# A change to a kernel

A Trainium2 kernel in raw Bass. Each change is traced through the code before it is run; then its result is given, and at the end why.

## The inputs

From the reference program:

~~~python
kernel_name = 'mk_xattn_seq_d2_seqx_r4_9b0c7c'
~~~

The reference program's inputs, by name, type and shape:

~~~text
x: float32 [16, 256, 256]
ctx_1024: float32 [16, 77, 256]
mask_BxS_ff1: float32 [16, 256]
L0_xattn_sa_wq: float32 [256, 256]
L0_xattn_sa_wk: float32 [256, 256]
L0_xattn_sa_wv: float32 [256, 256]
L0_xattn_sa_wo: float32 [256, 256]
L0_xattn_ca_wq: float32 [256, 256]
L0_xattn_ca_wk: float32 [256, 256]
L0_xattn_ca_wv: float32 [256, 256]
L0_xattn_ca_wo: float32 [256, 256]
L0_xattn_ff_w1: float32 [1024, 256]
L0_xattn_ff_b1: float32 [1024]
L0_xattn_ff_w2: float32 [256, 1024]
L0_xattn_ff_b2: float32 [256]
L0_xattn_ln1_g: float32 [256]
L0_xattn_ln1_b: float32 [256]
L0_xattn_ln2_g: float32 [256]
L0_xattn_ln2_b: float32 [256]
L0_xattn_ln3_g: float32 [256]
L0_xattn_ln3_b: float32 [256]
L1_xattn_Wq: float32 [256, 256]
L1_xattn_bq: float32 [256]
L1_xattn_Wk: float32 [256, 256]
L1_xattn_bk: float32 [256]
L1_xattn_Wv: float32 [256, 256]
L1_xattn_bv: float32 [256]
L1_xattn_Wg: float32 [512, 256]
L1_xattn_bg: float32 [256]
~~~

## The kernel

This version passes the check below. Parts that the changes do not touch are left out, as marked.

~~~python
from contextlib import ExitStack
import concourse.bass as bass
from concourse import mybir
F32 = mybir.dt.float32
F32R = mybir.dt.float32r
BF16 = mybir.dt.bfloat16
I32 = mybir.dt.int32
ACT = mybir.ActivationFunctionType
ALU = mybir.AluOpType
AX = mybir.AxisListType
P = 128
B = 16
S = 256
SC = 77
D = 256
H = 16
DH = D // H
F = 1024
KT = D // P
QT = S // P
NT = B * QT
FT = F // P
CT = B * SC
G = 4
SCALE = 1.0 / 16.0
MASK = -1e10
EPS = 1e-6
TINY = 1e-30
ROOT_BITS, ROOT_SLOPE, ROOT_SHIFT = float(0x5F1FFFF9), -0.703952253, 2.38924456 * 0.703952253
TERMS = [(0, 0), (0, 1), (0, 2), (1, 0), (1, 1), (2, 0)]
NTERM = len(TERMS)
# ... lines 32 to 37 stand in the diff
def f32(ap):
    return ap.bitcast(F32)
def atleast(eng, s, v):
    if not (isinstance(v, int) and v <= 0):
        eng.wait_ge(s, v)
class Sems:
    def __init__(self, nc):
        self.nc, self.held, self.n = nc, [], 0
    def stage(self, fn, *args, **kw):
        made = fn(self.nc, *args, **kw)
        self.nc.clear_and_free_semaphores(self.held)
        self.nc.all_engine_barrier()
        self.held = []
        return made
    def __call__(self, name):
        self.n += 1
        self.held.append(self.nc.alloc_semaphore(f"{name}_{self.n}"))
        return self.held[-1]
def placed(nc, ctx, t, name, shape, ty):
    t.place[name] = -(-nc.sbuf_base // 32) * 32
    return ctx.enter_context(nc.sbuf_tensor(name, shape, ty))
# ... lines 59 to 64 left out
def causal_head(nc, ctx, t):
    sb = lambda n, s, ty: placed(nc, ctx, t, "a_" + n, s, ty)
    t.xh = [sb(f"xh{i}", [P, KT, S], F32R) for i in range(2)]
    t.xl = [sb(f"xl{i}", [P, KT, S], F32R) for i in range(2)]
    t.parts = [sb(f"parts{i}", [P, 2, 3, KT, S], BF16) for i in range(2)]
    t.rest = sb("rest", [P, 2 * KT, S], F32)
    t.first_stack = [sb(n, [KX, H, S], BF16) for n in ("sq0", "sk0")]
    made = lambda n: ctx.enter_context(nc.semaphore("a_" + n))
    t.stacked = [made(f"stacked{i}") for i in range(NSTK)]
    t.s_xh, t.s_xl, t.s_qk, t.s_p1, t.s_r1, t.s_p2, t.s_p3 = (made(n) for n in ("xh", "xl", "qk", "p1", "r1", "p2", "p3"))
# ... lines 75 to 80 left out
def context_products(nc, ctx, sem, t, a, sw, d):
    sb = lambda n, s, ty: ctx.enter_context(nc.sbuf_tensor("x_" + n, s, ty))
    ps = lambda n: ctx.enter_context(nc.psum_tensor("x_" + n, [P, 512], F32))
    A = lambda n: a["L0_xattn_" + n]
    NC = len(CCH)
# ... lines 86 to 89 left out
    names = ("cwk", "wkT", "wvT", "wg2", "cwv", "wv", "wqT", "wg1", "swq", "swk", "swv", "swo")
    raw = {n: spare(KT * CT + KT * D * i, D) if i < 11 else sb("raw_" + n, [P, KT, D], F32)[:] for i, n in enumerate(names)}
    cf = spare(0, CT)
    ch, cl = sb("ctx_high", [P, KT, CT], F32R), sb("ctx_low", [P, KT, CT], F32R)
    cwk = [sb(f"cwk{i}", [P, KT, D], F32R) for i in range(2)]
# ... lines 95 to 98 left out
    parts = sb("parts", [P, 3, B, KT, SC], BF16)
# ... lines 100 to 102 left out
    at = lambda n, s, ty, place, off=0: nc.alloc_sbuf_tensor_at("x_" + n, s, ty, offset=t.place[place] + off)
# ... lines 104 to 109 left out
    cb0 = sb("cb0", [1, 1], F32)
    at_res = lambda n, s, ty, words: nc.alloc_sbuf_tensor_at("x_" + n, s, ty, offset=t.place["res"] + 4 * words)
    cbf, cb = at_res("cbf", [1, CT], F32, KT * CT + KT * D), at_res("cb", [1, B, 2, SCE], F32R, 0)
    kps, tps, fps = [ps(f"k{i}") for i in range(2)], [ps(f"t{i}") for i in range(2)], [ps(f"f{i}") for i in range(2)]
    vps, vec = ps("v"), ps("vec")
    w_loaded = {n: sem("xw_" + n) for n in raw}
    small, c_loaded = sem("x_small"), [sem("x_ctx") for _ in range(NC)]
    names = ("pads", "ch", "cl", "wh", "wl", "k", "kp1", "kr", "kp2", "kp3", "wkq", "wkqh", "wkql", "a", "ah", "al", "w2", "w2h", "w2l", "wqg",
             "wqgh", "wqgl", "vec", "colv", "rowa", "rowb", "rowh", "rowl", "cb", "cbf", "cbh", "cbl", "vv", "vvc", "vs", "vsc")
    (s_pads, s_ch, s_cl, s_wh, s_wl, s_k, s_kp1, s_kr, s_kp2, s_kp3, s_wkq, s_wkqh, s_wkql, s_a, s_ah, s_al, s_w2, s_w2h, s_w2l, s_wqg,
     s_wqgh, s_wqgl, s_vec, s_colv, s_rowa, s_rowb, s_rowh, s_rowl, s_cb, s_cbf, s_cbh, s_cbl, s_vv, s_vvc, s_vs,
     s_vsc) = (sem("x_" + n) for n in names)
    k_stored, a_stored, g_stored, row_stored, cb_stored = (sem("x_stored_" + n) for n in ("k", "a", "g", "row", "cb"))
    split = [("cwk", cwk[0][:], cwk[1][:], 1.0), ("swq", sw[0][0][:], sw[0][1][:], SCALE), ("swk", sw[1][0][:], sw[1][1][:], 1.0),
             ("cwv", cwv[0][:], cwv[1][:], 1.0), ("wv", wvv[0][:, :, 0:D], wvv[1][:, :, 0:D], 1.0), ("swv", sw[2][0][:], sw[2][1][:], 1.0),
             ("swo", sw[3][0][:], sw[3][1][:], 1.0)]
    lay = lambda w: w.rearrange("(k p) c -> p k c", p=P)
    two = lambda v: v[:].rearrange("p (k s) -> p k s", k=KT)
    byb = lambda v, c0, cn: v[:, c0:c0 + cn].rearrange("p (b s) -> p b s", s=SC)
    with nc.Block() as block:
# ... lines 130 to 135 stand in the diff
                         ("swk", A("sa_wk")), ("swv", A("sa_wv")), ("swo", A("sa_wo"))):
                sp.dma_start(raw[n], lay(w)).then_inc(w_loaded[n], 16)
            for i in range(2):
                sp.dma_start(t.x[i][:], a["xT"][i].rearrange("(k p) s -> p k s", p=P)).then_inc(t.x_loaded[i], 16)
            for n, v in t.rows.items():
                sp.dma_start(v[:], A(n).partition_broadcast(P)).then_inc(small, 16)
# ... lines 142 to 156 stand in the diff
            sp.wait_ge(s_pads, 2)
            sp.dma_start(d.cb, f32(cb[:].rearrange("o b x s -> o (b x s)"))).then_inc(cb_stored, 16)
            sp.wait_ge(s_wqgl, 1)
            sp.dma_start(d.wqg, f32(wqg[:].rearrange("p x k c -> p (x k c)"))).then_inc(g_stored, 16)
            for i in range(NTOK):
                r = rows_of(i)
                sp.wait_ge(s_vvc, i + 1)
                sp.dma_start(d.vv[i * P:i * P + r], vv[i % NRING][0:r]).then_inc(t.value_stored[i % NRING], 16)
                sp.wait_ge(s_vsc, i + 1)
                sp.dma_start(d.vc[i * P:i * P + r], vs[i % NRING][0:r]).then_inc(t.value_stored[i % NRING], 16)
            for v in (k_stored, a_stored, g_stored, row_stored, cb_stored):
                sp.wait_ge(v, 16)
            sp.wait_ge(small, 16 * (len(t.rows) + len(t.cols) + 1 + 2))
        @block.tensor
        def _(pe):
            mt = nc.tensor.matmul
            def plain(out, a_, b_, start=True, stop=True):
                for kt in range(KT):
                    last = mt(out, a_(kt), b_(kt), start=start and kt == 0, stop=stop and kt == KT - 1, skip_group_check=True)
                return last
            def square(f, left, right):
                for ot in range(KT):
                    last = plain(fps[f][:, ot * D:(ot + 1) * D], lambda kt: raw[left][:, kt, ot * P:(ot + 1) * P], lambda kt: raw[right][:, kt, :])
                return last
# ... lines 181 to 186 stand in the diff
                if n == 0:
                    pe.wait_ge(s_wl, 1)
                if ot == 0:
                    pe.wait_ge(s_cl, c + 1)
# ... lines 191 to 199 stand in the diff
                plain(vec[:, ot:ot + 1], lambda kt: raw["wqT"][:, kt, ot * P:(ot + 1) * P], lambda kt: bk[:, kt:kt + 1])
                plain(vec[:, 2 + ot:3 + ot], lambda kt: raw["wkT"][:, kt, ot * P:(ot + 1) * P], lambda kt: bq[:, kt:kt + 1])
            plain(vec[0:1, 4:5], lambda kt: bq[:, kt:kt + 1], lambda kt: bk[:, kt:kt + 1])
            pe.wait_ge(w_loaded["wg1"], 16)
            plain(vec[0:1, D:2 * D], lambda kt: bv[:, kt:kt + 1], lambda kt: raw["wg2"][:, kt, :], stop=False)
            plain(vec[0:1, D:2 * D], lambda kt: bq[:, kt:kt + 1], lambda kt: raw["wg1"][:, kt, :], start=False).then_inc(s_vec, 1)
            def project_qk(c):
                pe.wait_ge(t.s_xl, c + 1)
                atleast(pe, t.s_r1, 2 * c)
                for i in range(2 * KT):
                    w, ot = divmod(i, KT)
                    last = mm3(nc.tensor, tps[w][:, ot * S:(ot + 1) * S], lambda x, kt: sw[w][x][:, kt, ot * P:(ot + 1) * P],
                               lambda y, kt: (t.xh, t.xl)[y][c][:, kt, :], range(KT))
                last.then_inc(t.s_qk, 2)
            pe.wait_ge(s_wl, 3)
            project_qk(0)
            pe.wait_ge(s_wkql, 1)
            for n in range(KT * NC):
                ot, c = divmod(n, NC)
                c0, cn = CCH[c]
                if n == NC:
                    project_qk(1)
                if n < 2:
                    pe.wait_ge(s_kr, KT * NC - 1 + n)
                atleast(pe, s_al, n - 1)
                mm3(nc.tensor, kps[n % 2][:, 0:cn], lambda x, kt: wkq[x][:, kt, ot * P:(ot + 1) * P],
                    lambda y, kt: (ch, cl)[y][:, kt, c0:c0 + cn], range(KT)).then_inc(s_a, 1)
            pe.wait_ge(s_colv, 1)
            for c, (c0, cn) in enumerate(CCH):
                if c < 2:
                    pe.wait_ge(s_al, KT * NC - 1 + c)
                atleast(pe, s_cbf, c - 1)
                plain(kps[c % 2][0:1, 0:cn], lambda kt: colv[:, 2 + kt:3 + kt], lambda kt: cf[:, kt, c0:c0 + cn]).then_inc(s_cb, 1)
            square(0, "wqT", "wg1").then_inc(s_wqg, 1)
            pe.wait_ge(s_w2l, 1)
            pe.wait_ge(s_wl, 5)
            pe.wait_ge(t.s_r1, 2 * EARLY)
            for i in range(NTOK):
                r = rows_of(i)
                tok = slice(i * P, i * P + r)
                atleast(pe, s_vvc, i - 1)
                mm3(nc.tensor, tps[i % 2][0:r, :], lambda x, kt: (ch, cl)[x][:, kt, tok], lambda y, kt: wvv[y][:, kt, :], range(KT)).then_inc(s_vv, 1)
                atleast(pe, s_vsc, i)
                mm3(nc.tensor, vps[0:r, 0:D], lambda x, kt: (ch, cl)[x][:, kt, tok], lambda y, kt: cwv[y][:, kt, :],
# ... lines 244 to 250 stand in the diff
            def weight_high(i):
                n, hi, lo, s = split[i]
                act.wait_ge(w_loaded[n], 16)
                nc.scalar.activation(hi, raw[n], ACT.Copy, scale=s).then_inc(s_wh, 1)
            def x_high(c):
                act.wait_ge(t.x_loaded[c], 16)
                nc.scalar.activation(t.xh[c][:], t.x[c][:], ACT.Copy).then_inc(t.s_xh, 1)
            def part_one(c):
                act.wait_ge(t.s_qk, 2 * (c + 1))
                for w in range(2):
                    last = nc.scalar.activation(t.parts[c][:, w, 0, :, :], two(tps[w]), ACT.Copy)
                last.then_inc(t.s_p1, 2)
            weight_high(0)
            for c, (c0, cn) in enumerate(CCH):
                act.wait_ge(c_loaded[c], 16)
                nc.scalar.activation(ch[:, :, c0:c0 + cn], cf[:, :, c0:c0 + cn], ACT.Copy).then_inc(s_ch, 1)
            for n in range(KT * NC):
                ot, c = divmod(n, NC)
                c0, cn = CCH[c]
                act.wait_ge(s_k, n + 1)
                nc.scalar.activation(parts[:, 0, c0 // SC:(c0 + cn) // SC, ot, :], byb(kps[n % 2], 0, cn), ACT.Copy).then_inc(s_kp1, 1)
                act.wait_ge(s_kr, n + 1)
# ... lines 273 to 279 stand in the diff
            act.wait_ge(s_w2, 1)
            nc.scalar.activation(wvv[0][:, :, D:2 * D], two(fps[1]), ACT.Copy).then_inc(s_w2h, 1)
            x_high(1)
            weight_high(3)
            weight_high(4)
            part_one(0)
            act.wait_ge(s_colv, 1)
            for n in range(KT * NC):
                ot, c = divmod(n, NC)
                c0, cn = CCH[c]
                act.wait_ge(s_a, n + 1)
                nc.scalar.activation(fold[:, c0 // SC:(c0 + cn) // SC, 0, ot, 0:SC], byb(kps[n % 2], 0, cn), ACT.Identity,
# ... lines 292 to 299 stand in the diff
                nc.scalar.activation(cb[:, c0 // SC:(c0 + cn) // SC, 0, 0:SC], byb(cbf, c0, cn), ACT.Copy).then_inc(s_cbh, 1)
            act.wait_ge(s_rowb, 1)
            nc.scalar.activation(row[:, 0, :], rowf[:], ACT.Copy).then_inc(s_rowh, 1)
            act.wait_ge(s_wqg, 1)
            nc.scalar.activation(wqg[:, 0, :, :], two(fps[0]), ACT.Copy).then_inc(s_wqgh, 1)
            for i in range(NTOK):
                r = rows_of(i)
                act.wait_ge(s_vv, i + 1)
                atleast(act, t.value_stored[i % NRING], 16 * 2 * (i // NRING))
                nc.scalar.activation(vv[i % NRING][0:r], tps[i % 2][0:r, :], ACT.Copy).then_inc(s_vvc, 1)
                if 5 + i < len(split):
                    weight_high(5 + i)
                if i == 1:
                    act.wait_ge(s_al, KT * NC)
                    act.wait_ge(s_pads, 1)
                    act.dma_start(d.fold.rearrange("p b x -> p (b x)"), f32(fold[:].rearrange("p b x k s -> p (b x k s)"))).then_inc(a_stored, 16)
        @block.vector
        def _(dve):
            def weight_low(i):
# ... lines 319 to 324 stand in the diff
                nc.vector.tensor_tensor(cl[:, :, c0:c0 + cn], cf[:, :, c0:c0 + cn], f32(ch[:, :, c0:c0 + cn]), ALU.subtract).then_inc(s_cl, 1)
            for n in range(KT * NC):
                ot, c = divmod(n, NC)
                c0, cn = CCH[c]
                dve.wait_ge(s_kp1, n + 1)
                atleast(dve, s_kp3, n - 1)
                nc.vector.tensor_tensor(byb(rest[n % 2], 0, cn), byb(kps[n % 2], 0, cn), parts[:, 0, c0 // SC:(c0 + cn) // SC, ot, :],
                                        ALU.subtract).then_inc(s_kr, 1)
                if n in (3, 4):
                    weight_low(n - 2)
            dve.wait_ge(s_wkqh, 1)
            nc.vector.scalar_tensor_tensor(wkq[1][:], two(fps[0]), SCALE, f32(wkq[0][:]), ALU.mult, ALU.subtract).then_inc(s_wkql, 1)
            dve.wait_ge(s_vec, 1)
            nc.vector.tensor_scalar(colv[:, 0:2], vec[:, 0:2], SCALE, None, ALU.mult)
            nc.vector.tensor_scalar(cb0[:], vec[0:1, 4:5], 1.0, None, ALU.mult)
            nc.vector.tensor_scalar(colv[:, 2:4], vec[:, 2:4], 1.0, None, ALU.mult).then_inc(s_colv, 1)
            nc.vector.tensor_copy(rowf[:, 0:D], bvr[:])
            nc.vector.tensor_tensor(rowf[:, D:2 * D], vec[0:1, D:2 * D], bgr[:], ALU.add).then_inc(s_rowb, 1)
            dve.wait_ge(s_w2h, 1)
            nc.vector.tensor_tensor(wvv[1][:, :, D:2 * D], two(fps[1]), f32(wvv[0][:, :, D:2 * D]), ALU.subtract).then_inc(s_w2l, 1)
            weight_low(3)
            weight_low(4)
            def remainder(c):
                dve.wait_ge(t.s_p1, 2 * (c + 1))
                atleast(dve, t.s_p3, c)
                for w in range(2):
                    last = nc.vector.tensor_tensor(t.rest[:, w * KT:(w + 1) * KT, :], two(tps[w]), t.parts[c][:, w, 0, :, :], ALU.subtract)
                last.then_inc(t.s_r1, 2)
            remainder(0)
            for n in range(KT * NC):
                ot, c = divmod(n, NC)
                c0, cn = CCH[c]
                dve.wait_ge(s_ah, n + 1)
                nc.vector.scalar_tensor_tensor(fold[:, c0 // SC:(c0 + cn) // SC, 1, ot, 0:SC], byb(kps[n % 2], 0, cn), colv[:, ot:ot + 1],
                                               f32(fold[:, c0 // SC:(c0 + cn) // SC, 0, ot, 0:SC]), ALU.add, ALU.subtract).then_inc(s_al, 1)
                if n == NC:
                    remainder(1)
            for c, (c0, cn) in enumerate(CCH):
                dve.wait_ge(s_cb, c + 1)
                nc.vector.tensor_scalar(cbf[:, c0:c0 + cn], kps[c % 2][0:1, 0:cn], cb0[:], SCALE, ALU.add, ALU.mult).then_inc(s_cbf, 1)
            for c, (c0, cn) in enumerate(CCH):
                dve.wait_ge(s_cbh, c + 1)
                nc.vector.tensor_tensor(cb[:, c0 // SC:(c0 + cn) // SC, 1, 0:SC], byb(cbf, c0, cn), f32(cb[:, c0 // SC:(c0 + cn) // SC, 0, 0:SC]),
                                        ALU.subtract).then_inc(s_cbl, 1)
            dve.wait_ge(s_rowh, 1)
            nc.vector.tensor_tensor(row[:, 1, :], rowf[:], f32(row[:, 0, :]), ALU.subtract).then_inc(s_rowl, 1)
            dve.wait_ge(s_wqgh, 1)
            nc.vector.tensor_tensor(wqg[:, 1, :, :], two(fps[0]), f32(wqg[:, 0, :, :]), ALU.subtract).then_inc(s_wqgl, 1)
            for i in range(NTOK):
                r = rows_of(i)
                dve.wait_ge(s_vs, i + 1)
                atleast(dve, t.value_stored[i % NRING], 16 * 2 * (i // NRING))
                nc.vector.tensor_copy(vs[i % NRING][0:r], vps[0:r, 0:D]).then_inc(s_vsc, 1)
                if 5 + i < len(split):
                    weight_low(5 + i)
        @block.gpsimd
        def _(pool):
            nc.gpsimd.memset(f32(fold[:, :, :, :, SC:SCE]), 0.0).then_inc(s_pads, 1)
            nc.gpsimd.memset(t.ident[:], 0.0).then_inc(const_zeroed, 1)
            nc.gpsimd.memset(t.identb[:], 0.0).then_inc(const_zeroed, 1)
            nc.gpsimd.memset(t.maskb[:], 0.0).then_inc(const_zeroed, 1)
            pool.wait_ge(const_zeroed, 3)
            for m in (t.ident, t.identb):
                nc.gpsimd.affine_select(out=m[:], in_=m[:], compare_op=ALU.not_equal, fill=1.0, base=0,
# ... lines 389 to 403 stand in the diff
            def part_three(c):
# ... lines 405 to 411 stand in the diff
            part_two(1)
            part_three(1)
            pool.wait_ge(s_cb, NC)
            nc.gpsimd.memset(f32(cb[:, :, :, SC:SCE]), 0.0).then_inc(s_pads, 1)
# ... lines 416 to 422 stand in the diff
    ST_LAG, EXP_LAG, SEL_LAG, AV_LAG = 20, 21, 22, 25
    CST_LAG, CAV_LAG, UP_LAG = 11, 13, 44
    groups = [range(0, 6), range(6, 11), range(11, 16)]
    CAUSAL, CROSS, GATED = 0, 1, 2
    ND, GV, LONE_H, LONE_XO = 3, 4, 9, 11
    x = t.x
    xh, xl, parts, rest = t.xh, t.xl, t.parts, t.rest
    sq, sk = ([first] + [sb(f"{n}{i}", [KX, H, S], BF16) for i in range(1, NSTK)] for first, n in zip(t.first_stack, ("sq", "sk")))
    vpad = [sb(f"vpad{i}", [P, QT, H, 2 * DH], F32) for i in range(NVP)]
    nm = [sb(f"nm{i}", [P, P], F32) for i in range(2)]
    mT = [sb(f"mT{i}", [64, P], BF16) for i in range(2)]
    pT = [sb(f"pT{i}", [P, 512], F32) for i in range(NPT)]
    tr = [sb(f"tr{i}", [P, 512], F32) for i in range(2)]
    rc = [sb(f"rc{i}", [P, 16], F32) for i in range(2)]
    on = [sb(f"on{i}", [P, 8, 2, DH], F32) for i in range(2)]
    o = [sb(f"o{i}", [P, KT, S], F32) for i in range(2)]
    oh, ol = sb("oh", [P, KT, S], F32R), sb("ol", [P, KT, S], F32R)
    stat, stat2, stat3 = (sb(n, [P, 6], F32) for n in ("stat", "stat2", "stat3"))
    v2, y2, q2, w2_ = (sb(n, [P, QT], F32)[:] for n in ("var2", "root2", "prod2", "dev2"))
    rstd2 = sb("rstd2", [P, NT], F32)
# ... lines 443 to 447 left out
    at = lambda n, s, ty, place, off=0: nc.alloc_sbuf_tensor_at("c_" + n, s, ty, offset=t.place[place] + off)
    half = H * S
    z1, z2 = (at(n, [P, QT, D], F32, x) for n, x in (("z1", "x0"), ("z2", "x1")))
    skx = [v[:].rearrange("p h s -> p (h s)")[:, 0:H * SC].rearrange("p (h s) -> p h s", h=H) for v in sk]
    vc = [v[0:SC, 0] for v in vpad]
    cxh, cxl = at("xh", [P, KT, S], F32R, "a_xh0"), at("xl", [P, KT, S], F32R, "a_xl0")
    fxh = [at("fxh0", [P, KT, S], F32R, "a_xh1"), at("fxh1", [P, KT, S], F32R, "a_pT4")]
    fxl = [at("fxl0", [P, KT, S], F32R, "a_xl1"), at("fxl1", [P, KT, S], F32R, "a_pT5")]
    cparts = [at(f"parts{i}", [P, 3, KT, S], BF16, f"a_parts{i}") for i in range(2)]
    crest = at("rest", [P, KT, S], F32, "a_rest")
    cq, co = t.next_split
    raw_w = [at(f"raw{i}", [P, 2, 512], F32, f"a_sk{i}", half) for i in range(NSTK)]
# ... lines 460 to 479 left out
    gxh = [gat(f"xh{i}", [P, KT, S], F32R, *p) for i, p in enumerate((("a_sq2", 0), ("a_sq2", 2 * quarter), ("a_sq3", 0)))]
    gxl = [gat(f"xl{i}", [P, KT, S], F32R, *p) for i, p in enumerate((("a_sq2", quarter), ("a_sq2", 3 * quarter), ("a_sq3", quarter)))]
# ... lines 482 to 489 left out
    onef, one, blank = gat("onef", [P, P], F32, "a_rest", 0), gat("one", [P, P], F32R, "a_rest", 4 * P), gat("blank", [P, SCE], F32, "a_rest", 8 * P)
# ... lines 491 to 496 left out
    x_loaded = t.x_loaded
# ... lines 498 to 501 left out
    nm_made, sk_ones, v_ones = sem("a_max_zeroed"), sem("a_stack_ones"), sem("a_value_ones")
    s_xh, s_xl, s_qk, s_p1, s_r1, s_p2, s_p3 = t.s_xh, t.s_xl, t.s_qk, t.s_p1, t.s_r1, t.s_p2, t.s_p3
# ... lines 504 to 511 left out
    names = ("z", "zr", "h", "ht", "xh", "xl", "q", "p1", "r1", "p2", "p3", "score", "max", "mt", "mh", "ml", "scoreT", "exp",
# ... lines 513 to 520 left out
    names = ("nmr", "half", "onef", "one", "pad", "z", "zg", "h", "ht", "xh", "xl", "sc", "max", "exp", "rec", "p", "pt", "pth", "ptl",
# ... lines 522 to 525 left out
    two = lambda v: v[:].rearrange("p (k s) -> p k s", k=KT)
# ... lines 527 to 570 left out
    with nc.Block() as block:
        @block.sync
        def _(sp):
            def load_x(c):
                atleast(sp, s_xl, c - 1)
                sp.dma_start(x[c % 2][:], xT_dram[c].rearrange("(k p) s -> p k s", p=P)).then_inc(x_loaded[c % 2], 16)
            def load_stacks(c):
                sp.wait_ge(s_p3, c + 1)
                atleast(sp, s_st, U * (c - NSTK + 1))
                q, k, done = sq[c % NSTK], sk[c % NSTK], stacked[c % NSTK]
                src = parts[c % 2]
# ... lines 582 to 584 left out
            def load_keys(c):
# ... lines 586 to 589 left out
                for n in (3, 2, 1):
                    for term in range(n):
                        sp.dma_start(skx[c % NSTK][row + term:row + n * DH:n].rearrange("r h s -> r (h s)"),
                                     d.kc[:, term, c].rearrange("(d e) x -> d e x", d=DH)).then_inc(c_stacked[c % NSTK], 16)
# ... lines 594 to 663 left out
        def _(pe):
            mt = nc.tensor.matmul
            def scores(g):
# ... lines 667 to 671 left out
                    pe.wait_ge(stacked[c % NSTK], 16 * 12 * (c // NSTK + 1))
                atleast(pe, s_max, g - 1)
                out = sps[g % 2]
                diag = out[:].rearrange("p (h k) -> p h k", h=len(heads))[:, :, w - P:w]
                mt(diag, t.identb[:], t.maskb[:, 0:len(heads), :], start=True, stop=False, skip_group_check=True)
                for i, h in enumerate(heads):
                    last = mt(out[:, i * w:(i + 1) * w], sq[c % NSTK][0:KS, h, qt * P:(qt + 1) * P], sk[c % NSTK][0:KS, h, 0:w],
                              start=False, stop=True, skip_group_check=True)
                last.then_inc(s_s, 1)
            def turn_max(c):
                if not real(c):
                    return
                pe.wait_ge(s_max, U * (c + 1))
                pe.wait_ge(s_vev, min(c + 3, B))
                atleast(pe, c_xl, c - (B - 4))
                nc.tensor.transpose(bank0[:, 0:P], nm[c % 2][:], t.ident[:]).then_inc(s_mt, 1)
            def scores_turned(g):
                c, u = divmod(g, U)
                if not real(c):
                    return
# ... lines 692 to 698 stand in the diff
                for i, h in enumerate(heads):
                    last = mt(stps[g % 2][:, i * w:(i + 1) * w], sk[c % NSTK][:, h, kt * P:(kt + 1) * P],
                              sq[c % NSTK][:, h, q0:S], start=True, stop=True, skip_group_check=True)
                last.then_inc(s_st, 1)
            def values(rr):
                c, r = divmod(rr, 4)
                if not real(c):
                    return
                j, ro = divmod(r, 2)
                if rr == 0:
                    pe.wait_ge(v_ones, NVP)
                pe.wait_ge(s_sel, 3 * rr + 3)
                if r == 0:
                    pe.wait_ge(s_vev, c + 1)
                if ro == 0:
                    atleast(pe, s_tr, 2 * (c - 1) + j + 1)
                col = ro * S
                for i in range(4):
                    mt(avps[j][32 * i:32 * i + 32, col:col + S], vpad[c % NVP][:, 0, 4 * r + i, :],
                       pT[(3 * rr + i // 2) % NPT][:, i % 2 * S:i % 2 * S + S], start=True, stop=False, skip_group_check=True)
# ... lines 719 to 722 left out
            def project_qk(c, i):
                if not real(c) or c < EARLY:
                    return
                if i == 0:
                    pe.wait_ge(s_xl, c + 1)
# ... lines 728 to 733 left out
                last = mm3(nc.tensor, misc[:, i * S:(i + 1) * S], lambda a, kt: (wq, wk)[w][a][:, kt, ot * P:(ot + 1) * P],
                           lambda a, kt: (xh, xl)[a][c % 2][:, kt, :], range(KT))
                if ot == 1:
                    last.then_inc(s_qk, 1)
            def project_v(c, kt_):
# ... lines 739 to 744 left out
                last = mm3(nc.tensor, bank0[:, kt_ * D:(kt_ + 1) * D], lambda a, kt: (xh, xl)[a][c % 2][:, kt, kt_ * P:(kt_ + 1) * P],
# ... lines 746 to 815 left out
            def cross_scores(c, u):
# ... lines 817 to 825 left out
                for i, h in enumerate(heads):
                    last = mt(s_ps[:, i * SC:(i + 1) * SC], sq[c % NSTK][0:KS, h, qt * P:(qt + 1) * P],
                              skx[c % NSTK][0:KS, h, :], start=True, stop=True, skip_group_check=True)
# ... lines 829 to 1011 left out
        def _(act):
            def x_high(c):
                if not real(c):
                    return
                act.wait_ge(x_loaded[c % 2], 16 * (c // 2 + 1))
                atleast(act, s_v, c - 1)
                nc.scalar.activation(xh[c % 2][:], x[c % 2][:], ACT.Copy).then_inc(s_xh, 1)
            def part_one(c, w):
# ... lines 1020 to 1024 left out
                nc.scalar.activation(parts[c % 2][:, w, 0, :, :], two((bank0, bank1)[w]), ACT.Copy).then_inc(s_p1, 1)
# ... lines 1026 to 1038 left out
            def shift_rows(c):
# ... lines 1040 to 1042 left out
                act.dma_start(sq[c % NSTK][KS:KX].rearrange("r h s -> r (h s)"), mT[c % 2][:]).then_inc(shifted[c % 2], 16)
# ... lines 1044 to 1120 left out
            def cross_shift_rows(c):
# ... lines 1122 to 1124 left out
                act.dma_start(sq[c % NSTK][KS:KX].rearrange("r h s -> r (h s)"), mT[c % 2][:]).then_inc(c_shifted[c % 2], 16)
# ... lines 1126 to 1220 left out
                act.wait_ge(g_xo, c + 1)
                atleast(act, g_gated, c - 1)
                nc.scalar.activation(gate[c % 2][:], xo(c)[:].rearrange("p (q c) -> p q c", q=QT)[:, :, D:2 * D], ACT.Tanh, scale=0.5).then_inc(g_fact, 1)
            def value_high(c):
                if not real(c):
                    return
                act.wait_ge(g_value[c % ND], 16 * (c // ND + 1))
                if c >= ND:
                    act.wait_ge(g_xo, c - ND + 1)
                nc.scalar.activation(gvv[c % ND][0:SC, 0, :], raw_vv[c % ND][:], ACT.Copy).then_inc(g_vh, 1)
            def gated_slot(e, k):
                if k == 0:
                    if e == -2:
                        gated_one()
                    gate_tanh(e - 2)
                    p_high(e - 1)
                if k == 1:
                    value_high(e - 1)
                if k == 2:
                    gated_exps(e)
# ... lines 1241 to 1246 stand in the diff
                if stage == CROSS:
                    cross_slot(n, s)
                if stage == GATED:
                    gated_slot(n, s)
        @block.vector
        def _(dve):
            def maxes(g):
                c, u = divmod(g, U)
                if not real(c):
                    return
                qt, heads, w = score_unit(u)
                dve.wait_ge(s_s, g + 1)
                if u == 0:
                    atleast(dve, s_mt, c - 1)
                nc.vector.tensor_reduce(nm[c % 2][:, QT * heads[0] + qt:QT * heads[-1] + qt + 1:QT],
                                        sps[g % 2][:].rearrange("p (h k) -> p h k", h=len(heads)),
                                        AX.X, ALU.max, negate=True).then_inc(s_max, 1)
            def shift_low(c):
                if not real(c):
                    return
                dve.wait_ge(s_mh, c + 1)
                nc.vector.tensor_tensor(mT[c % 2][2 * H:4 * H], bank0[0:2 * H, 0:P], mT[c % 2][0:2 * H], ALU.subtract).then_inc(s_ml, 1)
            def remainder(c, w):
# ... lines 1270 to 1274 left out
                nc.vector.tensor_tensor(rest[:, w * KT:(w + 1) * KT, :], two((bank0, bank1)[w]), parts[c % 2][:, w, 0, :, :],
                                        ALU.subtract).then_inc(s_r1, 1)
# ... lines 1277 to 1311 left out
            def next_weight_low(i):
                dve.wait_ge(s_wh, i + 1)
                nc.vector.scalar_tensor_tensor(t.next_split[i][1][:], t.next_weights[i][0][:], t.next_scale[i], f32(t.next_split[i][0][:]),
                                               ALU.mult, ALU.subtract).then_inc(s_wl, 1)
            for v in nm:
                nc.vector.memset(v[:], 0.0).then_inc(nm_made, 1)
            dve.wait_ge(nm_made, 2)
            def causal_slot(n, s):
                if s == 2:
                    shift_low(n - 1)
                maxes(U * n + s)
                if s == 1:
                    turn_back(n - 3, 1)
                if s == 3:
                    moments(n - 4, 0)
                if s == 4:
                    moments(n - 4, 1)
                if n == 10 and s in (6, 11):
                    next_weight_low(s // 11)
                if n == B - 4 and s == 9:
                    first_deviations(0, B // 2)
                if n == B and s == 9:
                    first_deviations(B // 2, B - 4)
                if s == 5:
# ... lines 1336 to 1343 stand in the diff
                    turn_av(n - 2, 1)
                if (n, s - 1) == out_slot(n - 3):
                    residual(n - 3)
            def centred(c):
                if not real(c):
                    return
                if c == 0:
                    dve.wait_ge(s_xl, B - 1)
                atleast(dve, c_h, c)
                for qt in range(QT):
                    n = QT * c + qt
                    nc.vector.scalar_tensor_tensor(z1[:, qt, :], t.res[:, n, :], t.mv[:, n, 0:1], ln1[0], ALU.subtract,
                                                   ALU.mult).then_inc(c_z, 1)
            def centred2(c):
                if not real(c):
                    return
                if c == 0:
                    dve.wait_ge(s_xl, B)
                atleast(dve, c_h2, c)
                for qt in range(QT):
                    n = QT * c + qt
                    nc.vector.scalar_tensor_tensor(z2[:, qt, :], t.res[:, n, :], t.mv[:, n, 0:1], ln2[0], ALU.subtract,
                                                   ALU.mult).then_inc(c_z2, 1)
            def weight_low(i):
# ... lines 1368 to 1376 left out
                nc.vector.tensor_tensor(lo, src, f32(hi), ALU.subtract).then_inc(c_wl, 1)
# ... lines 1378 to 1414 left out
            def cross_x_low(c):
# ... lines 1416 to 1418 left out
                nc.vector.tensor_tensor(cxl[:], two(hy), f32(cxh[:]), ALU.subtract).then_inc(c_xl, 1)
            def fx_low(c):
# ... lines 1421 to 1423 left out
                nc.vector.tensor_tensor(fxl[c % 2][:], two(hy), f32(fxh[c % 2][:]), ALU.subtract).then_inc(c_fxl, 1)
            def cross_remainder(c):
# ... lines 1426 to 1431 left out
                nc.vector.tensor_tensor(crest[:], two(qm), cparts[c % 2][:, 0, :, :], ALU.subtract).then_inc(c_r1, 1)
            def cross_shift_low(c):
# ... lines 1434 to 1436 left out
                nc.vector.tensor_tensor(mT[c % 2][2 * H:4 * H], qm[0:2 * H, 0:P], mT[c % 2][0:2 * H], ALU.subtract).then_inc(c_ml, 1)
# ... lines 1438 to 1550 left out
            def gated_x_low(c):
# ... lines 1552 to 1554 left out
                nc.vector.tensor_tensor(gxl[c % 3][:], two(turned_rows(c)), f32(gxh[c % 3][:]), ALU.subtract).then_inc(g_xl, 1)
            def p_low(c):
# ... lines 1557 to 1559 left out
                nc.vector.tensor_tensor(ptl[:], pt[0:SCE, 0:S].rearrange("p (q s) -> p q s", q=QT), f32(pth[:]), ALU.subtract).then_inc(g_ptl, 1)
# ... lines 1561 to 1615 left out
        def _(pool):
            def x_low(c):
                if not real(c):
                    return
                pool.wait_ge(s_xh, c + 1)
                atleast(pool, s_v, c - 1)
                nc.gpsimd.tensor_tensor(xl[c % 2][:], x[c % 2][:], f32(xh[c % 2][:]), ALU.subtract).then_inc(s_xl, 1)
            def part_two(c):
# ... lines 1624 to 1626 left out
                nc.gpsimd.tensor_copy(parts[c % 2][:, :, 1, :, :], rest[:].rearrange("p (w k) s -> p w k s", w=2)).then_inc(s_p2, 1)
            def part_three(c):
# ... lines 1629 to 1631 left out
                nc.gpsimd.tensor_tensor(parts[c % 2][:, :, 2, :, :], rest[:].rearrange("p (w k) s -> p w k s", w=2),
                                        parts[c % 2][:, :, 1, :, :], ALU.subtract).then_inc(s_p3, 1)
# ... lines 1634 to 1639 left out
                v = pT[g % NPT][:].rearrange("p (h q) -> p h q", h=len(heads))[:, :, 0:P]
                nc.gpsimd.affine_select(out=v, in_=v, compare_op=ALU.is_ge, fill=0.0, base=0,
                                        pattern=[[0, len(heads)], [1, P]], channel_multiplier=-1).then_inc(s_sel, 1)
            def scale(c, j):
                if not real(c):
                    return
                pool.wait_ge(s_rc, 2 * c + j + 1)
                atleast(pool, s_nt, 2 * (c - 1) + j + 1)
                nc.gpsimd.tensor_tensor(on[j][:], tr[j][:].rearrange("p (o q r) -> p q o r", o=2, r=32)[:, :, :, 0:DH],
                                        rc[j][:].rearrange("p (o q) -> p q o", o=2).unsqueeze(3).broadcast_to([P, 8, 2, DH]),
                                        ALU.mult).then_inc(s_on, 1)
            def o_low(c):
                if not real(c):
                    return
                pool.wait_ge(s_oh, c + 1)
                atleast(pool, s_y, c)
                nc.gpsimd.tensor_tensor(ol[:], o[c % 2][:], f32(oh[:]), ALU.subtract).then_inc(s_ol, 1)
            def causal_slot(n, s):
                causal(U * n + s - SEL_LAG)
                if s == 0:
                    scale(n - 3, 1)
                    if n >= 0:
                        x_low(n + 2)
                if n == -1 and 3 <= s < 3 + NVP:
                    nc.gpsimd.memset(vpad[s - 3][:, :, :, DH:2 * DH], 1.0).then_inc(v_ones, 1)
                if s == 3:
                    o_low(n - 3)
                if s == 6:
                    scale(n - 2, 0)
                if s == 8:
                    part_two(n + 2)
                if s == 9:
                    part_three(n + 2)
            def shifted_rows(c):
                if not real(c):
                    return
                pool.wait_ge(c_zr, c + 1)
                nc.gpsimd.tensor_tensor(t.res[:, QT * c:QT * c + QT, :], z1[:], ln1[1].unsqueeze(1).broadcast_to([P, QT, D]),
                                        ALU.add).then_inc(c_h, 1)
            def shifted_rows2(c):
                if not real(c):
                    return
                pool.wait_ge(c_z2r, c + 1)
                nc.gpsimd.tensor_tensor(t.res[:, QT * c:QT * c + QT, :], z2[:], ln2[1].unsqueeze(1).broadcast_to([P, QT, D]),
                                        ALU.add).then_inc(c_h2, 1)
# ... lines 1685 to 1690 left out
            def cross_part_three(c):
# ... lines 1692 to 1694 left out
                nc.gpsimd.tensor_tensor(cparts[c % 2][:, 2, :, :], crest[:], cparts[c % 2][:, 1, :, :], ALU.subtract).then_inc(c_p3, 1)
# ... lines 1696 to 1706 left out
            def cross_o_low(c):
# ... lines 1708 to 1713 left out
                nc.gpsimd.tensor_tensor(ol[:], o[0][:], f32(oh[:]), ALU.subtract).then_inc(c_ol, 1)
            def hidden_low(n):
# ... lines 1716 to 1722 left out
                nc.gpsimd.tensor_tensor(hl(m), hid[n % NHID][:], f32(hh(m)), ALU.subtract).then_inc(c_hl, 1)
# ... lines 1724 to 1750 left out
            def value_low(c):
# ... lines 1752 to 1754 left out
                nc.gpsimd.tensor_tensor(gvv[c % ND][0:SC, 1, :], raw_vv[c % ND][:], f32(gvv[c % ND][0:SC, 0, :]), ALU.subtract).then_inc(g_vl, 1)
# ... lines 1756 to 1798 left out
def program(nc, a, out):
    with ExitStack() as whole:
# ... lines 1801 to 1814 left out
        d.kc = nc.dram_tensor("kc_parts", (P, 3, B, KT * SC), BF16).ap()
# ... lines 1816 to 1819 left out
        d.row = nc.dram_tensor("bias_row", (1, 4 * D), F32).ap()
        d.cb = nc.dram_tensor("key_bias", (1, B * 2 * SCE), F32).ap()
        A = lambda n: a["L0_xattn_" + n]
        with ExitStack() as mid:
            t.next_split = [[sb(f"{n}{i}", [P, KT, D], F32R, mid) for i in range(2)] for n in ("ca_wq", "ca_wo")]
            t.next_scale = (SCALE, 1.0)
            with ExitStack() as ctx:
# ... lines 1827 to 1830 left out
                t.x_loaded = [whole.enter_context(nc.semaphore(f"x_first_{i}")) for i in range(2)]
                t.next_weights = [(sb("raw_" + n, [P, KT, D], F32, ctx), A(n).rearrange("(k p) c -> p k c", p=P)) for n in ("ca_wq", "ca_wo")]
# ... lines 1833 to 1835 left out
                run(causal_cross_feed_gated, ctx, sem, t, *sw, a["x"].rearrange("b (q p) d -> b p q d", p=P), a["xT"],
                    t.cols["ff_b1"], rows["ff_b2"], (rows["ln1_g"][:], rows["ln1_b"][:]), (rows["ln2_g"][:], rows["ln2_b"][:]),
                    (rows["ln3_g"][:], rows["ln3_b"][:]), d, A("ff_w1"), A("ff_w2"), out.rearrange("b (q p) d -> b p q d", p=P))
def kernel(**inputs):
# ... lines 1840 to 1844 left out
    laid["xT"] = np.ascontiguousarray(laid["x"].transpose(0, 2, 1))
    laid["ctxT"] = np.ascontiguousarray(laid.pop("ctx_1024").reshape(CT, D).T)
    laid["WqT"] = np.ascontiguousarray(laid.pop("L1_xattn_Wq").T)
    laid["WkT"] = np.ascontiguousarray(laid.pop("L1_xattn_Wk").T)
    laid["WvT"] = np.ascontiguousarray(laid["L1_xattn_Wv"].T)
    for n in ("sa_wq", "sa_wk", "sa_wv", "sa_wo", "ca_wq", "ca_wk", "ca_wv", "ca_wo", "ff_w1", "ff_w2"):
        laid["L0_xattn_" + n] = np.ascontiguousarray(laid["L0_xattn_" + n].T)
    for n in ("sa_wq", "sa_wk", "ca_wq", "ca_wk"):
# ... lines 1853 to 1867 left out
~~~

## The check

Each version is built for the chip and then run in the instruction-level simulator with its race detector on. The run must end, and the outputs must be finite and agree with the reference within bounds. A version can fail by a data race, a semaphore race, a deadlock, NaN or inf, wrong values, a read of memory that it has not written, or a refusal by the build. The simulator fills memory that was never written with NaN and refuses most reads of bytes that still belong to an earlier tile.

## Change 1, to the kernel above

~~~diff
--- before.py
+++ after.py
@@ -32,6 +32,7 @@
 KS = NTERM * DH
 KX = KS + 2
 NSTK, EARLY = 4, 2
+PAIR_OF_ONES = 1.0 + 0x3F80 / 2.0 ** 23
 CB = 6
 CCH = [(c * SC, min(CB, B - c) * SC) for c in range(0, B, CB)]
 SCE = SC + 1
@@ -130,6 +131,7 @@
         @block.sync
         def _(sp):
             src = a["ctxT"].rearrange("(k p) c -> p k c", p=P)
+            sp.dma_start(raw["wkT"], lay(a["WkT"])).then_inc(w_loaded["wkT"], 16)
             for i, (c0, cn) in enumerate(CCH):
                 sp.dma_start(cf[:, :, c0:c0 + cn], src[:, :, c0:c0 + cn]).then_inc(c_loaded[i], 16)
             for n, w in (("cwv", A("ca_wv")), ("wv", a["L1_xattn_Wv"]), ("wg1", a["L1_xattn_Wg"][0:D, :]), ("swq", A("sa_wq")),
@@ -142,15 +144,17 @@
             for n, v in t.cols.items():
                 sp.dma_start(v[:], a[n + "_col"]).then_inc(small, 16)
             sp.dma_start(t.mask[:], a["maskT"]).then_inc(small, 16)
+            sp.wait_ge(s_kp3, KT * NC)
+            sp.dma_start(d.kc.rearrange("p t b x -> p (t b x)"), parts[:].rearrange("p t b k s -> p (t b k s)")).then_inc(k_stored, 16)
             sp.wait_ge(t.s_xl, EARLY)
+            for c in (2, 3):
+                sp.dma_start(t.x[c % 2][:], a["xT"][c].rearrange("(k p) s -> p k s", p=P)).then_inc(t.x_loaded[c % 2], 16)
             sp.wait_ge(t.s_p3, 1)
             for rows, term, i in stack_rows():
                 sp.dma_start(t.first_stack[0][rows].rearrange("r h s -> r (h s)"),
                              t.parts[0][:, 0, term].rearrange("p k s -> p (k s)")).then_inc(t.stacked[0], 16)
                 sp.dma_start(t.first_stack[1][rows].rearrange("r h s -> r (h s)"),
                              t.parts[0][:, 1, i].rearrange("p k s -> p (k s)")).then_inc(t.stacked[0], 16)
-            for c in (2, 3):
-                sp.dma_start(t.x[c % 2][:], a["xT"][c].rearrange("(k p) s -> p k s", p=P)).then_inc(t.x_loaded[c % 2], 16)
             sp.wait_ge(s_rowl, 1)
             sp.dma_start(d.row, f32(row[:].rearrange("o x c -> o (x c)"))).then_inc(row_stored, 16)
             sp.wait_ge(s_cbl, NC)
@@ -181,6 +185,9 @@
             pe.wait_ge(w_loaded["wkT"], 16)
             pe.wait_ge(w_loaded["wqT"], 16)
             square(0, "wkT", "wqT").then_inc(s_wkq, 1)
+            pe.wait_ge(w_loaded["wvT"], 16)
+            pe.wait_ge(w_loaded["wg2"], 16)
+            square(1, "wvT", "wg2").then_inc(s_w2, 1)
             for n in range(KT * NC):
                 ot, c = divmod(n, NC)
                 c0, cn = CCH[c]
@@ -191,9 +198,6 @@
                 atleast(pe, s_kr, n - 1)
                 mm3(nc.tensor, kps[n % 2][:, 0:cn], lambda x, kt: cwk[x][:, kt, ot * P:(ot + 1) * P],
                     lambda y, kt: (ch, cl)[y][:, kt, c0:c0 + cn], range(KT)).then_inc(s_k, 1)
-            pe.wait_ge(w_loaded["wvT"], 16)
-            pe.wait_ge(w_loaded["wg2"], 16)
-            square(1, "wvT", "wg2").then_inc(s_w2, 1)
             pe.wait_ge(small, 16 * (len(t.rows) + len(t.cols) + 1 + 2))
             bq, bk, bv = t.cols["bq"], t.cols["bk"], t.cols["bv"]
             for ot in range(KT):
@@ -244,7 +248,7 @@
                     range(KT)).then_inc(s_vs, 1)
         @block.scalar
         def _(act):
-            for n, w in (("wkT", a["WkT"]), ("wqT", a["WqT"]), ("cwk", A("ca_wk")), ("wvT", a["WvT"]), ("wg2", a["L1_xattn_Wg"][D:2 * D, :])):
+            for n, w in (("wqT", a["WqT"]), ("cwk", A("ca_wk")), ("wvT", a["WvT"]), ("wg2", a["L1_xattn_Wg"][D:2 * D, :])):
                 act.dma_start(raw[n], lay(w)).then_inc(w_loaded[n], 16)
             act.dma_start(bgr[:], a["L1_xattn_bg"].unsqueeze(0)).then_inc(small, 16)
             act.dma_start(bvr[:], a["L1_xattn_bv"].unsqueeze(0)).then_inc(small, 16)
@@ -273,7 +277,7 @@
                 nc.scalar.activation(parts[:, 1, c0 // SC:(c0 + cn) // SC, ot, :], byb(rest[n % 2], 0, cn), ACT.Copy).then_inc(s_kp2, 1)
                 if n in (2, 3):
                     weight_high(n - 1)
-                if n == 4:
+                if n == 3:
                     x_high(0)
             act.wait_ge(s_wkq, 1)
             nc.scalar.activation(wkq[0][:], two(fps[0]), ACT.Copy, scale=SCALE).then_inc(s_wkqh, 1)
@@ -292,8 +296,6 @@
                                      bias=colv[:, ot:ot + 1]).then_inc(s_ah, 1)
                 if n == NC:
                     part_one(1)
-            act.wait_ge(s_kp3, KT * NC)
-            act.dma_start(d.kc.rearrange("p t b x -> p (t b x)"), parts[:].rearrange("p t b k s -> p (t b k s)")).then_inc(k_stored, 16)
             act.wait_ge(s_cb, NC)
             for c, (c0, cn) in enumerate(CCH):
                 act.wait_ge(s_cbf, c + 1)
@@ -319,6 +321,7 @@
                 n, hi, lo, s = split[i]
                 dve.wait_ge(s_wh, i + 1)
                 nc.vector.scalar_tensor_tensor(lo, raw[n], s, f32(hi), ALU.mult, ALU.subtract).then_inc(s_wl, 1)
+            nc.vector.memset(t.first_stack[1][KS:KX].bitcast(F32), PAIR_OF_ONES)
             weight_low(0)
             for c, (c0, cn) in enumerate(CCH):
                 dve.wait_ge(s_ch, c + 1)
@@ -389,15 +392,17 @@
                                         pattern=[[-1, P]], channel_multiplier=1).then_inc(const_made, 1)
             nc.gpsimd.affine_select(out=t.maskb[:], in_=t.maskb[:], compare_op=ALU.is_ge, fill=MASK, base=0,
                                     pattern=[[0, G], [-1, P]], channel_multiplier=1).then_inc(const_made, 1)
+            def x_low(c):
+                pool.wait_ge(t.s_xh, c + 1)
+                nc.gpsimd.tensor_tensor(t.xl[c][:], t.x[c][:], f32(t.xh[c][:]), ALU.subtract).then_inc(t.s_xl, 1)
             for n in range(KT * NC):
                 ot, c = divmod(n, NC)
                 c0, cn = CCH[c]
                 pool.wait_ge(s_kp2, n + 1)
                 nc.gpsimd.tensor_tensor(parts[:, 2, c0 // SC:(c0 + cn) // SC, ot, :], byb(rest[n % 2], 0, cn),
                                         parts[:, 1, c0 // SC:(c0 + cn) // SC, ot, :], ALU.subtract).then_inc(s_kp3, 1)
-            def x_low(c):
-                pool.wait_ge(t.s_xh, c + 1)
-                nc.gpsimd.tensor_tensor(t.xl[c][:], t.x[c][:], f32(t.xh[c][:]), ALU.subtract).then_inc(t.s_xl, 1)
+                if n == 4:
+                    x_low(0)
             def part_two(c):
                 pool.wait_ge(t.s_r1, 2 * (c + 1))
                 nc.gpsimd.tensor_copy(t.parts[c][:, :, 1, :, :], t.rest[:].rearrange("p (w k) s -> p w k s", w=2)).then_inc(t.s_p2, 1)
@@ -405,7 +410,6 @@
                 pool.wait_ge(t.s_p2, c + 1)
                 nc.gpsimd.tensor_tensor(t.parts[c][:, :, 2, :, :], t.rest[:].rearrange("p (w k) s -> p w k s", w=2),
                                         t.parts[c][:, :, 1, :, :], ALU.subtract).then_inc(t.s_p3, 1)
-            x_low(0)
             x_low(1)
             part_two(0)
             part_three(0)
@@ -416,7 +420,6 @@
 def causal_cross_feed_gated(nc, ctx, sem, t, wq, wk, wv, wo, x_dram, xT_dram, b1, b2, ln1, ln2, ln3, d, w1_dram, w2_dram, out):
     sb = lambda n, s, ty: placed(nc, ctx, t, "a_" + n, s, ty)
     ps = lambda n, c: ctx.enter_context(nc.psum_tensor("a_" + n, [P, c], F32))
-    PAIR_OF_ONES = 1.0 + 0x3F80 / 2.0 ** 23
     U, V, VS = 12, 8, 6
     NU = U * B
     NPT, NVP, NPX, NHID = 6, 4, 4, 3
@@ -692,7 +695,7 @@
                 kt, heads, q0 = turned_unit(u)
                 w = S - q0
                 if g == 0:
-                    pe.wait_ge(sk_ones, NSTK)
+                    pe.wait_ge(sk_ones, 16 * (NSTK - 1))
                 if u == 0:
                     pe.wait_ge(shifted[c % 2], 16 * (c // 2 + 1))
                 atleast(pe, s_exp, g - 1)
@@ -1241,6 +1244,8 @@
                     gated_x_high(e + 1)
                 if k == 3:
                     normed(e + 3)
+            for v in sk[1:]:
+                act.dma_start(v[KS:KX].rearrange("r h s -> r (h s)"), sk[0][KS:KX].rearrange("r h s -> r (h s)")).then_inc(sk_ones, 16)
             for stage, n, s in order:
                 if stage == CAUSAL:
                     causal_slot(n, s)
@@ -1336,8 +1341,6 @@
                     turn_av(n - 2, 0)
                 if s in (6, 7):
                     remainder(n + 2, s - 6)
-                if n == -2 and s >= 8:
-                    nc.vector.memset(sk[s - 8][KS:KX].bitcast(F32), PAIR_OF_ONES).then_inc(sk_ones, 1)
                 if s == 8:
                     turn_back(n - 2, 0)
                 if s == 11:
~~~

### Trace

1. The hunks in order.
   - `PAIR_OF_ONES` becomes a module constant; its local copy goes.
   - The `raw["wkT"]` load moves from the ACT queue to the front of the SP queue.
   - The `d.kc` store moves from ACT to SP behind `s_kp3`. The x loads for c = 2, 3 move ahead of the `s_p3` wait and the stack DMAs.
   - `square(1, "wvT", "wg2")` with its two waits moves before PE's key loop; it touches bank `fps[1]` and `s_w2`.
   - `x_high(0)` moves from n == 4 to n == 3.
   - A DVE memset of `t.first_stack[1][KS:KX]` becomes the first DVE instruction of stage one.
   - Pool's `x_low(0)` moves inside its loop, at n == 4.
   - PE waits for `sk_ones` at 48 instead of 4. ACT fills `sk[1:]` by three DMAs from `sk[0]`; the four DVE memsets go.

2. Constants. KS = 6*16 = 96, KX = 98, NSTK = 4, KT*NC = 2*3 = 6. The chunks hold 6, 6 and 4 batches. The constant is 1 + 0x3F80/2^23, whose fp32 bits are 0x3F803F80, a pair of bf16 ones. The new view is [2, 16, 256] bf16, read as [2, 16, 128] fp32, starting at partition 96. The memset is an SBUF write of a 4-byte dtype, the same form as the removed one. The module name is defined before either function runs.

3. The wkT load. Does another write share `w_loaded["wkT"]`? ACT's tuple no longer has that name, so one DMA gives 16 and PE's `wait_ge(w_loaded["wkT"], 16)` needs all of it. Its slot is i = 1, words 2976 to 3487 of the spare area. `cbf` is laid over the same words, but DVE writes it only after `s_cb`. PE increments that after its `vec` reads of wkT, and PE's matmuls complete in program order. The move leaves that order as it was.

4. The early square. PE waits for wvT and wg2, both issued by ACT at its head with no wait before them, so they arrive. The eight banks are k0, k1, t0, t1, f0, f1, v and vec; [P, 512] fp32 fills one each. Does anything else write `fps[1]` before ACT reads it? `square(0, ...)` uses `fps[0]`, both times. ACT still waits `s_w2` 1, and DVE reads after `s_w2h`. One writer and two ordered readers touch that bank. The late `square(0, "wqT", "wg1")` comes after DVE's `wkql` read of `fps[0]`, through `s_wkql`.

5. The key store on SP. At n = 5 Pool's sixth increment follows `wait_ge(s_kp2, 6)`. ACT raised that after writing `parts` term 1, and term 0 lies earlier on the same queue, signalled by `s_kp1` and carried through `s_kr`. So all three terms are written before the DMA reads. Completion goes to `k_stored`, on which SP waits 16 at the end. `parts` is an allocation of its own.

6. Can SP's `wait_ge(s_kp3, 6)` close a cycle? The key loop needs context chunks, cwk, `s_wl` 1 and, on ACT, `w_loaded["swq"]` at n = 2, and `w_loaded["swk"]` and `x_loaded[0]` at n = 3. SP issues every one of these, or ACT does at its head, before SP blocks. PE's `small` wait comes after the loop; its loads are also issued by then. No edge leads back to SP.

7. Reordered x work. ACT at n = 3 does kp2 number 4, then weight_high(2), then x_high(0). Pool at n = 4 does kp3 number 5, then waits `s_xh` 1. ACT needs nothing from Pool to reach x_high(0) at n = 3: DVE's remainder for n = 3 asks `s_kp3` 2. For n = 5 DVE asks 4, already given. After the loop Pool runs x_low(1), waiting `s_xh` 2. ACT raises it after the `s_w2` section, and that needs nothing beyond PE, DVE and loads already issued.

8. The reload of x. c = 2 writes `t.x[0]` after `s_xl` 2. x_low(0) and x_low(1) have then both finished reading, each after its `s_xh`. Can the second +16 on `x_loaded[0]` meet ACT's wait for 16? No: that wait precedes s_xh, which precedes s_xl. Stage two asks 16*(2//2+1) = 32, which fits. The stack DMAs read `t.parts[0]`, not x, so swapping their order with these loads is harmless.

9. Overlays. `x_low(0)` now writes `t.xl[0]` while key trip n = 5 may be running, and the memset touches `a_sk0` rows 96 and 97 at the start. If stage-one scratch placed by `at(...)` sat on `a_xl0` or `a_sk0`, remainders could be spoiled or the ones overwritten. The placing lines 104 to 109 are left out. Printed overlays use `"res"`, whose lifetimes are checked above. This stays open and unproven; it lowers confidence.

10. Do stage one's stack DMAs hit the ones? They write `first_stack[1][rows]` for the stacked terms, whose extent is KS = 96 rows; `stack_rows` itself is not printed. The score matmuls read `0:KS` as exactly those terms, and the two rows from 96 serve the shift.

11. Who orders the unsignalled memset before ACT's DMA reads? The memset is first on DVE, followed in stage one by many DVE instructions with waits. `Sems.stage` then emits `self.nc.all_engine_barrier()` before the next stage's function. The last `weight_low(6)` result, `sw[3][1]`, is likewise handed over with no stage-two semaphore. A DMA from ACT is issued on its sequencer after the barrier, so the source is written. In-flight stack DMAs touch other partitions.

12. The three copies. For v in `sk[1:]` each moves two rows of 4096 bf16, same dtype, contiguous, +16 each: 48 in all. PE waits `16 * (NSTK - 1)` = 48 at g == 0, before any matmul over `sk[...][:, h, ...]`, which reads 98 partitions. As the Trainium skill's DMA page on semaphore increments says, only the full count proves landing; the full total of all three is taken here, so their finishing order does not matter. For sk0 the barrier serves.

13. Does the stage overwrite these rows too soon? `load_stacks` writes the lower rows. `scores` reads `0:KS` and may run during the copies on disjoint partitions. `raw_w` covers the upper half of each sk, but belongs to the feed stage, after turned scores that follow PE's wait. The ACT DMAs need only the barrier, so there is no hang: they wait on nothing and are issued before `causal_slot`. The new tensors sk1 to sk3 reuse stage-one space; its readers and stores end before the barrier, SP having waited for every store.

14. Weighing. Counts, banks and waits agree in every printed line, and no cycle appears. The riskiest new access is ACT's read of `sk[0][KS:KX]` after an unsignalled memset, closed by `self.nc.all_engine_barrier()`. The remaining doubt is an unseen overlay on `a_sk0` or `a_xl0`, which would give wrong values or a race. The forecast is that the version passes.

Verdict before the run: it passes the check (chance of passing: 80 in 100).

### Result

The version passed the check. It also gave the right result on a Trainium2 chip.

## Why change 1 passed

A near version failed with a data race:

~~~text
RaceCondition: Serialization hazard (Pool instruction with Q7 core 6 writing SBUF partitions 96-111 then Pool instruction with Q7 core 0 writing SBUF partitions 96-111): the earlier instruction is Pool instruction #8 and engine Pool is only synchronized with Pool instructions through #4 when the current instruction issues; two Q7 cores both reading, or both writing, the same 16 SBUF partitions at the same time can corrupt data and hang the Pool engine (seen on trn2 hardware). Make the Pool engine wait for the earlier instruction's completion before it issues the current one.
Earlier instruction:
[cut]
~~~

From that version to this one:

~~~diff
--- before.py
+++ after.py
@@ -322,4 +322,5 @@
                 dve.wait_ge(s_wh, i + 1)
                 nc.vector.scalar_tensor_tensor(lo, raw[n], s, f32(hi), ALU.mult, ALU.subtract).then_inc(s_wl, 1)
+            nc.vector.memset(t.first_stack[1][KS:KX].bitcast(F32), PAIR_OF_ONES)
             weight_low(0)
             for c, (c0, cn) in enumerate(CCH):
@@ -386,5 +387,4 @@
             nc.gpsimd.memset(t.identb[:], 0.0).then_inc(const_zeroed, 1)
             nc.gpsimd.memset(t.maskb[:], 0.0).then_inc(const_zeroed, 1)
-            nc.gpsimd.memset(t.first_stack[1][KS:KX].bitcast(F32), PAIR_OF_ONES)
             pool.wait_ge(const_zeroed, 3)
             for m in (t.ident, t.identb):
@@ -696,5 +696,5 @@
                 w = S - q0
                 if g == 0:
-                    pe.wait_ge(sk_ones, NSTK - 1)
+                    pe.wait_ge(sk_ones, 16 * (NSTK - 1))
                 if u == 0:
                     pe.wait_ge(shifted[c % 2], 16 * (c // 2 + 1))
@@ -1245,4 +1245,6 @@
                 if k == 3:
                     normed(e + 3)
+            for v in sk[1:]:
+                act.dma_start(v[KS:KX].rearrange("r h s -> r (h s)"), sk[0][KS:KX].rearrange("r h s -> r (h s)")).then_inc(sk_ones, 16)
             for stage, n, s in order:
                 if stage == CAUSAL:
@@ -1662,6 +1664,4 @@
                     if n >= 0:
                         x_low(n + 2)
-                if n == 0 and 1 <= s < NSTK:
-                    nc.gpsimd.memset(sk[s][KS:KX].bitcast(F32), PAIR_OF_ONES).then_inc(sk_ones, 1)
                 if n == -1 and 3 <= s < 3 + NVP:
                     nc.gpsimd.memset(vpad[s - 3][:, :, :, DH:2 * DH], 1.0).then_inc(v_ones, 1)
~~~

The easiest place to break is the fill of the ones rows, `[KS:KX]`, which start at partition 96. In this version Pool does not do this fill. DVE runs `nc.vector.memset(t.first_stack[1][KS:KX].bitcast(F32), PAIR_OF_ONES)`, and three ACT DMAs copy the rows to `sk[1:]`. `self.nc.all_engine_barrier()` stands between the memset and the copies, and `pe.wait_ge(sk_ones, 16 * (NSTK - 1))` takes the full 48.

The near version filled these rows with `nc.gpsimd.memset`, behind Pool work on all partitions. By the message, an earlier Pool instruction had core 6 writing partitions 96-111, and the current one had core 0 writing the same 16, with Pool synchronized only through #4. That fits an operand starting at 96, because cores are counted from the operand's start. The message's printed part does not name the pair. Likely it is the `maskb` memset or another early full-height Pool write, then the `first_stack` memset, which came before `pool.wait_ge(const_zeroed, 3)`.

The deciding rule comes from the message. The skill's GPSIMD page agrees that consecutive Pool instructions are no barrier between cores. The kernel before the change used DVE memsets for these rows, which kept Pool off them too.

The trace in hindsight. Steps 11 and 12 decided it: the barrier orders memset before copies, and 3 * 16 = 48 is awaited. No step asked which engine may fill rows starting at 96, where the near version failed.

Step 13 is false: "SP having waited for every store". SP's last waits cover `k_stored`, `a_stored`, `g_stored`, `row_stored`, `cb_stored` and `small`; the `d.vv` and `d.vc` stores raise `t.value_stored`, for which the stage's end has no wait.

Step 7 is false where it says that ACT needs nothing from Pool to reach `x_high(0)`: ACT waits for `s_kr` 4, and DVE's remainder for n = 3 waits for `s_kp3` 2, which Pool raises. There is still no cycle, because Pool gives those two increments at n = 0 and n = 1, before its wait in `x_low(0)`.

Step 9 overstates when it says that the lifetimes of the `"res"` overlays are checked above: step 3 checks only `cbf`, and `cb`, at word 0 of `"res"`, is not checked.

Steps 9, 10 and 13 rest on left-out lines: overlays, `stack_rows`, where sk1 to sk3 lie, and when `raw_w` is loaded. The pass shows that the checker found no clash in any of them, and the chip run gave the right result.

To carry over. When a small fill starting at a partition other than 0 is moved between engines, check on Pool which Q7 cores touch its 16-partition groups, counted from the operand's start, and whether Pool waits for the earlier Pool write of the same partitions. For DMA copies that replace such fills, recount the wait at 16 per DMA.
